# A change to a kernel

A Trainium2 kernel in raw Bass. Each change is traced through the code before it is run; then its result is given, and at the end why.

## The inputs

From the reference program:

~~~python
kernel_name = 'mk_dlrm_tower_d1_rec_r8_170c80'
~~~

The reference program's inputs, by name, type and shape:

~~~text
r_dense_t: float32 [512, 256]
ids: int32 [512, 26]
tbl_0: float32 [1250, 64]
tbl_1: float32 [12500, 64]
tbl_2: float32 [125000, 64]
tbl_3: float32 [12500, 64]
tbl_4: float32 [1250, 64]
tbl_5: float32 [1000, 64]
tbl_6: float32 [12500, 64]
tbl_7: float32 [1250, 64]
tbl_8: float32 [12500, 64]
tbl_9: float32 [125000, 64]
tbl_10: float32 [1000, 64]
tbl_11: float32 [1000, 64]
tbl_12: float32 [1250, 64]
tbl_13: float32 [12500, 64]
tbl_14: float32 [12500, 64]
tbl_15: float32 [12500, 64]
tbl_16: float32 [12500, 64]
tbl_17: float32 [1000, 64]
tbl_18: float32 [1000, 64]
tbl_19: float32 [1250, 64]
tbl_20: float32 [1000, 64]
tbl_21: float32 [125000, 64]
tbl_22: float32 [1000, 64]
tbl_23: float32 [1250, 64]
tbl_24: float32 [1000, 64]
tbl_25: float32 [1000, 64]
W_top1: float32 [768, 512]
b_top1: float32 [512]
W_top2: float32 [512, 256]
b_top2: float32 [256]
W_top3: float32 [256, 1]
L0_rec_Wd: float32 [128, 256]
L0_rec_gd: float32 [128]
L0_rec_bd: float32 [128]
L0_rec_Ws: float32 [128, 64]
L0_rec_gs: float32 [128]
L0_rec_bs: float32 [128]
L0_rec_Wsi: float32 [32, 26]
L0_rec_gsi: float32 [32]
L0_rec_bsi: float32 [32]
L0_rec_Wl: float32 [512, 528]
L0_rec_gl: float32 [512]
L0_rec_bl: float32 [512]
~~~

## The kernel

This version passes the check below.

~~~python
from contextlib import ExitStack
import concourse.bass as bass
from concourse import mybir
F32 = mybir.dt.float32
I32 = mybir.dt.int32
ALU = mybir.AluOpType
ACT = mybir.ActivationFunctionType
AX = mybir.AxisListType.X
P = 128
BATCH, NSP, DSP = 512, 26, 64
E, PROJ = 128, 32
FLIN, FOUT = 512, 384
DENSE, H1, H2 = 256, 512, 256
EPS = 1e-5
GS = 4
ROWS = GS * NSP
UG = 4
US = UG * GS
UNITS = BATCH // US
BU = 8
BS = BU * US
BLOCKS = BATCH // BS
PAIRS = BATCH * NSP // P // 2
SLOTS = PAIRS // BLOCKS
JQ = PROJ // 4
KD, KZ, K1, K2 = DENSE // P, FOUT // P, H1 // P, H2 // P
FC = FLIN // P
WL_PIECES = 4
SMALL = [0]
for width in (KD * E, 2 * E, 2 * E, GS * PROJ, GS * PROJ, ROWS + 1, P, K1 + 2 * K2 + 2 * KZ):
    SMALL.append(SMALL[-1] + width)
def pairs_until(m):
    return -(-(m * 2 * ROWS) // P)
def tower(nc, table, ids, small, rows, bs_rows, dense, wl, w1, w2, out):
    with ExitStack() as ctx:
        def sb(name, shape, dt=F32):
            return ctx.enter_context(nc.sbuf_tensor(name, shape, dt))
        def ps(name):
            return ctx.enter_context(nc.psum_tensor(name, [P, 512], F32))
        def sem(name):
            return ctx.enter_context(nc.semaphore(name))
        ids_sb = sb("ids_sb", [P, 2, 2 * PAIRS], I32)
        row_id = sb("row_id", [P, 2 * PAIRS], I32)
        small_sb = sb("small_sb", [P, SMALL[-1]])
        (wd_f, ws_sb, wsm_sb, wsi_sb, wsim_sb, gones_sb, eye_sb, cols_sb) = (
            small_sb[:, lo:hi] for lo, hi in zip(SMALL[:-1], SMALL[1:]))
        wd_sb = wd_f.rearrange("p (k e) -> p k e", k=KD)
        b1_c = cols_sb[:, 0:K1]
        b2_c = cols_sb[:, K1:K1 + K2]
        w3_c = cols_sb[:, K1 + K2:K1 + 2 * K2]
        gl_c = cols_sb[:, K1 + 2 * K2:K1 + 2 * K2 + KZ]
        bl_c = cols_sb[:, K1 + 2 * K2 + KZ:K1 + 2 * K2 + 2 * KZ]
        rows_sb = sb("rows_sb", [P, 3 * E + 2 * PROJ])
        gs_b, gd_b, bd_b = (rows_sb[:, n * E:(n + 1) * E] for n in range(3))
        gsi_b = rows_sb[:, 3 * E:3 * E + PROJ]
        bsi_b = rows_sb[:, 3 * E + PROJ:3 * E + 2 * PROJ]
        ones = sb("ones", [P, P])
        eps_c = sb("eps_c", [P, 1])
        means = sb("means", [P, 4])
        ws_c = sb("ws_c", [P, 2 * E])
        wsi_0 = sb("wsi_0", [ROWS, GS * PROJ])
        wsi_c = sb("wsi_c", [ROWS + 1, GS * PROJ])
        dense_sb = sb("dense_sb", [P, KD, BATCH])
        wl_sb = sb("wl_sb", [P, JQ, FLIN])
        wl_neg = sb("wl_neg", [P, FLIN])
        wl_mean = sb("wl_mean", [P, JQ])
        w1_sb = sb("w1_sb", [P, KZ + KD, H1])
        w2_sb = sb("w2_sb", [P, K1, H2])
        xstat = sb("xstat", [P, 4, 6])
        xmv = sb("xmv", [P, 4, 2])
        xsd = sb("xsd", [P, 4])
        xr = sb("xr", [P, 4])
        xn = sb("xn", [P, 4, E])
        xg = sb("xg", [P, 4, E])
        xb = sb("xb", [P, 4, E])
        xT = sb("xT", [P, BATCH])
        g_sb = sb("g_sb", [P, SLOTS, P])
        sT = sb("sT", [P, SLOTS * P])
        square = sb("square", [P, 2, UG, E])
        ssA = sb("ssA", [P, 2, UG])
        sdA = sb("sdA", [P, 2, UG])
        rA = sb("rA", [P, 2, UG])
        y1 = sb("y1", [ROWS + 1, 2, UG, E])
        sqB = sb("sqB", [P, 2, US * PROJ])
        ssB = sb("ssB", [P, 2, US])
        sdB = sb("sdB", [P, 2, US])
        rB = sb("rB", [P, 2, US])
        T = sb("T", [P, 2, US, 1 + PROJ])
        Zt = sb("Zt", [P, BLOCKS, JQ, BS])
        sqO = sb("sqO", [P, FC * BS])
        sdO = sb("sdO", [P, BS])
        rO = sb("rO", [P, BS])
        zn = sb("zn", [P, KZ, BS])
        zT = sb("zT", [P, KZ, BATCH])
        hd = sb("hd", [P, K1, BATCH])
        h1s = sb("h1s", [P, K1, BATCH])
        h1T = sb("h1T", [P, K1, BATCH])
        h2T = sb("h2T", [P, K2, BATCH])
        y_sb = sb("y_sb", [1, BATCH])
        psT, psZ = ps("psT"), ps("psZ")
        psW = [ps("psW0"), ps("psW1")]
        psS = [w[:, KZ * BS:(KZ + 1) * BS] for w in psW]
        psA = [ps("psA0"), ps("psA1")]
        psB = [ps("psB0"), ps("psB1")]
        psX = psW[0]
        psD = [psW[1], psW[0], psW[1], psW[0]]
        psH = [psA[0], psA[1], psB[0], psB[1]]
        psL = [psZ, psW[0]]
        psY = psT
        d_ids, d_small, d_rows, d_bs, d_dense, d_wl, d_w1d, d_w1, d_w2, d_out = (
            sem(n) for n in ("d_ids", "d_small", "d_rows", "d_bs", "d_dense", "d_wl", "d_w1d", "d_w1", "d_w2", "d_out"))
        gathered = [sem(f"gathered{n}") for n in range(SLOTS)]
        ids_added = sem("ids_added")
        prep = sem("prep")
        wsi_summed = sem("wsi_summed")
        x_mul, x_sd, x_tr = sem("x_mul"), sem("x_sd"), sem("x_tr")
        xT_ready = sem("xT_ready")
        wl_summed, wl_ready = sem("wl_summed"), sem("wl_ready")
        pair_transposed, sT_ready = sem("pair_transposed"), sem("sT_ready")
        A_done, A_summed, A_sd, A_recip, y1_ready = (sem(n) for n in ("A_done", "A_summed", "A_sd", "A_recip",
                                                                      "y1_ready"))
        B_done, B_squared, B_summed, B_sd, B_recip = (sem(n) for n in ("B_done", "B_squared", "B_summed", "B_sd",
                                                                       "B_recip"))
        T_normed, T_scaled, T_ready, x_in = (sem(n) for n in ("T_normed", "T_scaled", "T_ready", "x_in"))
        Z_done, Z_kept = sem("Z_done"), sem("Z_kept")
        W_done, W_squared, W_summed, W_sd, W_recip, W_normed, z_ready = (
            sem(n) for n in ("W_done", "W_squared", "W_summed", "W_sd", "W_recip", "W_normed", "z_ready"))
        h1_done, h1_ready, h2_done, h2_ready, y_done, y_ready = (
            sem(n) for n in ("h1_done", "h1_ready", "h2_done", "h2_ready", "y_done", "y_ready"))
        hd_done, hd_ready, h1_sum = sem("hd_done"), sem("hd_ready"), sem("h1_sum")
        WSI_0, WS_C, WSI_C, X_STAT, X_MV, X_R, X_N, X_G = range(6, 14)
        block = ctx.enter_context(nc.Block())
        @block.sync
        def _(sp):
            sp.dma_start(ids_sb[:, :, :], ids).then_inc(d_ids, 16)
            sp.dma_start(small_sb[:, :], small).then_inc(d_small, 16)
            sp.wait_ge(gathered[1], 32)
            sp.dma_start(w1_sb[:, KZ:, :], w1[:, KZ:, :]).then_inc(d_w1d, 16)
            for n in range(WL_PIECES):
                sp.wait_ge(gathered[2 + n], 32)
                if n:
                    sp.wait_ge(d_wl, 16 * n)
                js = slice(n * JQ // WL_PIECES, (n + 1) * JQ // WL_PIECES)
                sp.dma_start(wl_sb[:, js, :], wl[:, js, :]).then_inc(d_wl, 16)
            sp.wait_ge(gathered[2 + WL_PIECES], 32)
            sp.dma_start(w1_sb[:, 0:KZ, :], w1[:, 0:KZ, :]).then_inc(d_w1, 16)
            sp.wait_ge(gathered[SLOTS - 1], 32)
            sp.dma_start(w2_sb[:, :, :], w2).then_inc(d_w2, 16)
            sp.wait_ge(y_ready, 2)
            sp.dma_start(out.rearrange("b o -> o b"), y_sb[:, :]).then_inc(d_out, 16)
            sp.wait_ge(d_out, 16)
        @block.gpsimd
        def _(pool):
            pool.wait_ge(d_ids, 16)
            pool.tensor_tensor(row_id[:, :], ids_sb[:, 0, :], ids_sb[:, 1, :], ALU.add).then_inc(ids_added, 1)
            pool.wait_ge(ids_added, 1)
            for k in range(PAIRS):
                if k >= SLOTS:
                    pool.wait_ge(pair_transposed, k - SLOTS + 1)
                for h in range(2):
                    pool.indirect_dma_start(
                        g_sb[:, k % SLOTS, h * DSP:(h + 1) * DSP], None, table,
                        bass.IndirectOffsetOnAxis(row_id[:, 2 * k + h:2 * k + h + 1], 0),
                    ).then_inc(gathered[k % SLOTS], 16)
        @block.tensor
        def _(pe):
            def transposes(u, m):
                if u:
                    pe.wait_ge(sT_ready, u)
                for n, k in enumerate(range(pairs_until(m), pairs_until(m + 1))):
                    pe.wait_ge(gathered[k], 32 * (u // BU + 1))
                    pe.transpose(psT[:, n * P:(n + 1) * P], g_sb[:, k, :], eye_sb).then_inc(pair_transposed, 1)
            def project(u, m):
                pe.wait_ge(sT_ready, u + 1)
                if u >= 2:
                    pe.wait_ge(y1_ready, u - 1)
                for g in range(2):
                    mm = pe.matmul(psA[m % 2][0:ROWS, g * 2 * E:(g + 1) * 2 * E],
                                   sT[:, (2 * m + g) * ROWS:(2 * m + g + 1) * ROWS], ws_c[:, :],
                                   start=True, stop=True)
                mm.then_inc(A_done, 1)
            def mix(u, m):
                pe.wait_ge(y1_ready, u + 1)
                if u == 0:
                    pe.wait_ge(prep, WSI_C)
                    pe.wait_ge(d_bs, 16)
                if u >= 2:
                    pe.wait_ge(T_normed, u - 1)
                for g in range(UG):
                    mm = pe.matmul(psB[m % 2][:, g * P:(g + 1) * P], y1[:, m % 2, g, :], wsi_c[:, :],
                                   start=True, stop=True)
                mm.then_inc(B_done, 1)
            def inner(u, m):
                pe.wait_ge(T_ready, u + 1)
                pe.wait_ge(x_in, u + 1)
                if u >= 2:
                    pe.wait_ge(Z_kept, u - 1)
                for s in range(US):
                    mm = pe.matmul(psZ[(m % 2) * PROJ:(m % 2 + 1) * PROJ, s * PROJ:(s + 1) * PROJ],
                                   T[:, m % 2, s, 1:1 + PROJ], T[:, m % 2, s, 0:PROJ], start=True, stop=True)
                mm.then_inc(Z_done, 1)
            def linear(b, lo, hi, s0=0, s1=BS):
                if lo == 0:
                    pe.wait_ge(Z_kept, BU * b + s1 // US)
                    if b == 0:
                        pe.wait_ge(wl_ready, 1)
                        pe.wait_ge(hd_ready, K1)
                    elif b >= 2:
                        pe.wait_ge(W_normed, b - 1)
                for n in range(lo, hi):
                    f, j = n // JQ, n % JQ
                    mm = pe.matmul(psW[b % 2][:, f * BS + s0:f * BS + s1], wl_sb[:, j, f * P:(f + 1) * P],
                                   Zt[:, b, j, s0:s1], start=(j == 0), stop=(j == JQ - 1))
                if hi == FC * JQ and s1 == BS:
                    mm.then_inc(W_done, 1)
            def linear_sums(b):
                pe.wait_ge(W_squared, b + 1)
                for f in range(FC):
                    mm = pe.matmul(psS[b % 2], ones[:, :], sqO[:, f * BS:(f + 1) * BS],
                                   start=(f == 0), stop=(f == FC - 1))
                mm.then_inc(W_summed, 1)
            def dense_part(f, k):
                if f == 0 and k == 0:
                    pe.wait_ge(d_w1d, 16)
                if f == 1 and k == 0:
                    pe.wait_ge(prep, X_N)
                if f >= 2 and k == 0:
                    pe.wait_ge(hd_ready, f - 1)
                mm = pe.matmul(psD[f][:, :], w1_sb[:, KZ + k, f * P:(f + 1) * P], dense_sb[:, k, :],
                               start=(k == 0), stop=(k == KD - 1))
                if k == KD - 1:
                    mm.then_inc(hd_done, 1)
            def add_dense(f):
                pe.wait_ge(h1_sum, f + 1)
                pe.matmul(psH[f][:, BATCH - BS:BATCH], eye_sb, hd[:, f, BATCH - BS:BATCH], start=True, stop=False)
            def layer1(f, b0, b1):
                for k in range(KZ):
                    mm = pe.matmul(psH[f][:, b0 * BS:b1 * BS], w1_sb[:, k, f * P:(f + 1) * P],
                                   zT[:, k, b0 * BS:b1 * BS], start=(k == 0 and b1 < BLOCKS), stop=(k == KZ - 1))
                if b1 >= BLOCKS - 1:
                    mm.then_inc(h1_done, 1)
            def layer2(b0, b1):
                for k in range(K1):
                    pe.wait_ge(h1_ready, k + 1 + (K1 if b1 == BLOCKS else 0))
                    for f in range(K2):
                        mm = pe.matmul(psL[f][:, b0 * BS:b1 * BS], w2_sb[:, k, f * P:(f + 1) * P],
                                       h1T[:, k, b0 * BS:b1 * BS], start=(k == 0), stop=(k == K1 - 1))
                        if k == K1 - 1:
                            mm.then_inc(h2_done, 1)
            def output(b0, b1):
                if b1 == BLOCKS:
                    pe.wait_ge(y_ready, 1)
                for k in range(K2):
                    pe.wait_ge(h2_ready, (K2 if b1 == BLOCKS else 0) + k + 1)
                    mm = pe.matmul(psY[0:1, b0 * BS:b1 * BS], w3_c[:, k:k + 1], h2T[:, k, b0 * BS:b1 * BS],
                                   start=(k == 0), stop=(k == K2 - 1))
                mm.then_inc(y_done, 1)
            pe.wait_ge(d_dense, 16)
            pe.wait_ge(d_small, 16)
            for s in range(4):
                for k in range(KD):
                    mm = pe.matmul(psX[:, s * E:(s + 1) * E], dense_sb[:, k, s * P:(s + 1) * P],
                                   wd_sb[:, k, :], start=(k == 0), stop=(k == KD - 1))
            mm.then_inc(x_mul, 1)
            transposes(0, 0)
            pe.wait_ge(prep, WSI_0)
            pe.matmul(psZ[0:ROWS + 1, 0:GS * PROJ], gones_sb[0:ROWS, :], wsi_0[:, :], start=True,
                      stop=True).then_inc(wsi_summed, 1)
            pe.wait_ge(prep, WS_C)
            project(0, 0)
            def step(t):
                b, n = (t - 11) // BU, (t - 11) % BU
                if 0 <= t + 2 < UNITS:
                    transposes(t + 2, (t + 2) % BU)
                if b in (0, 1):
                    linear(b, 4 * n, 4 * n + 4)
                if b == 2 and n < 5:
                    ends = (0, 4, 8, 12, 20, FC * JQ)
                    linear(b, ends[n], ends[n + 1])
                if 0 <= t - 3 < UNITS:
                    inner(t - 3, (t - 3) % BU)
                if t == 2:
                    pe.wait_ge(x_tr, 1)
                    for s in range(4):
                        mm = pe.transpose(psZ[:, s * P:(s + 1) * P], xb[:, s, :], eye_sb)
                    mm.then_inc(x_tr, 1)
                if 0 <= t < UNITS:
                    mix(t, t % BU)
                if 0 <= t + 2 < UNITS:
                    project(t + 2, (t + 2) % BU)
                if b in (1, 2) and n == 1:
                    linear_sums(b - 1)
                if 2 <= t < 2 + K1 * KD:
                    dense_part((t - 2) // KD, (t - 2) % KD)
            for t in range(-1, UNITS):
                step(t)
            step(UNITS)
            linear(BLOCKS - 1, 0, FC * JQ, 0, BS // 2)
            step(UNITS + 1)
            linear_sums(2)
            pe.wait_ge(y1_ready, UNITS)
            pe.wait_ge(d_w1, 16)
            pe.wait_ge(z_ready, 2)
            layer1(0, 0, 2)
            layer1(1, 0, 2)
            step(UNITS + 2)
            linear(BLOCKS - 1, 0, FC * JQ, BS // 2, BS - US)
            pe.wait_ge(T_normed, UNITS)
            layer1(2, 0, 2)
            layer1(3, 0, 2)
            linear(BLOCKS - 1, 0, FC * JQ, BS - US, BS)
            pe.wait_ge(z_ready, 3)
            for f in range(K1):
                layer1(f, 2, 3)
            linear_sums(BLOCKS - 1)
            for f in range(K1):
                add_dense(f)
            pe.wait_ge(d_w2, 16)
            layer2(0, BLOCKS - 1)
            pe.wait_ge(z_ready, BLOCKS)
            for f in range(K1):
                layer1(f, BLOCKS - 1, BLOCKS)
            output(0, BLOCKS - 1)
            layer2(BLOCKS - 1, BLOCKS)
            output(BLOCKS - 1, BLOCKS)
        @block.scalar
        def _(act):
            def rows_out(u, m):
                lo, hi = pairs_until(m), pairs_until(m + 1)
                act.wait_ge(pair_transposed, SLOTS * (u // BU) + hi)
                if u >= BU:
                    act.wait_ge(A_done, u - BU + 2)
                act.activation(sT[:, lo * P:hi * P], psT[:, 0:(hi - lo) * P], ACT.Copy).then_inc(sT_ready, 1)
            def squares_a(u, m):
                act.wait_ge(A_done, u + 1)
                for g in range(UG):
                    last = act.activation(square[0:ROWS, m % 2, g, :], psA[m % 2][0:ROWS, g * E:(g + 1) * E], ACT.Square,
                                          accum_out=ssA[0:ROWS, m % 2, g:g + 1])
                last.then_inc(A_summed, 1)
            def deviation_a(u, m):
                act.wait_ge(A_summed, u + 1)
                if u >= 2:
                    act.wait_ge(A_recip, u - 1)
                act.activation(sdA[0:ROWS, m % 2, :], ssA[0:ROWS, m % 2, :], ACT.Sqrt, bias=eps_c[0:ROWS, :],
                               scale=1.0 / E).then_inc(A_sd, 1)
            def squares_b(u, m):
                act.wait_ge(B_done, u + 1)
                if u >= 2:
                    act.wait_ge(B_summed, u - 1)
                act.activation(sqB[:, m % 2, :], psB[m % 2][:, :], ACT.Square).then_inc(B_squared, 1)
            def deviation_b(u, m):
                act.wait_ge(B_summed, u + 1)
                if u >= 2:
                    act.wait_ge(B_recip, u - 1)
                act.activation(sdB[:, m % 2, :], ssB[:, m % 2, :], ACT.Sqrt, bias=eps_c[:, :],
                               scale=1.0 / PROJ).then_inc(B_sd, 1)
            def enter_x(u, m):
                if u >= 2:
                    act.wait_ge(Z_done, u - 1)
                if u == 0:
                    act.wait_ge(xT_ready, 1)
                act.activation(T[:, m % 2, :, 0:1], xT[:, u * US:(u + 1) * US].rearrange("p (s o) -> p s o", o=1),
                               ACT.Copy).then_inc(x_in, 1)
            def keep_z(u, m):
                act.wait_ge(Z_done, u + 1)
                src = psZ[(m % 2) * PROJ:(m % 2 + 1) * PROJ, :].rearrange("p (s q j) -> p s q j", s=US, j=JQ)
                for q in range(4):
                    dst = Zt[q * PROJ:(q + 1) * PROJ, u // BU, :, m * US:(m + 1) * US].rearrange("p j s -> p s j")
                    last = act.activation(dst, src[:, :, q, :], ACT.Copy)
                last.then_inc(Z_kept, 1)
            def sum_wl(j):
                act.wait_ge(d_wl, 16 * (j * WL_PIECES // JQ + 1))
                if j:
                    act.wait_ge(wl_summed, j)
                act.activation(wl_neg[:, :], wl_sb[:, j, :], ACT.Copy, scale=-1.0 / FLIN,
                               accum_out=wl_mean[:, j:j + 1]).then_inc(wl_summed, 1)
            def center_wl(j):
                act.wait_ge(wl_summed, j + 1)
                last = act.activation(wl_sb[:, j, :], wl_sb[:, j, :], ACT.Identity, bias=wl_mean[:, j:j + 1])
                if j == JQ - 1:
                    last.then_inc(wl_ready, 1)
            def squares_w(b):
                act.wait_ge(W_done, b + 1)
                if b >= 1:
                    act.wait_ge(W_summed, b)
                act.activation(sqO[:, :], psW[b % 2][:, :], ACT.Square).then_inc(W_squared, 1)
            def deviation_w(b):
                act.wait_ge(W_summed, b + 1)
                if b >= 1:
                    act.wait_ge(W_recip, b)
                act.activation(sdO[:, :], psS[b % 2], ACT.Sqrt, bias=eps_c[:, :],
                               scale=1.0 / FLIN).then_inc(W_sd, 1)
            def scale_z(b):
                act.wait_ge(W_normed, b + 1)
                for k in range(KZ):
                    last = act.activation(zT[:, k, b * BS:(b + 1) * BS], zn[:, k, :], ACT.Identity,
                                          bias=bl_c[:, k:k + 1], scale=gl_c[:, k:k + 1])
                last.then_inc(z_ready, 1)
            act.dma_start(dense_sb[:, :, :], dense).then_inc(d_dense, 16)
            act.dma_start(rows_sb[:, :], rows.broadcast_to([P, rows.shape[1]])).then_inc(d_rows, 16)
            act.dma_start(y1[ROWS:ROWS + 1, :, :, :], bs_rows).then_inc(d_bs, 16)
            rows_out(0, 0)
            act.wait_ge(prep, X_MV)
            act.activation(xsd[:, :], xmv[:, :, 1], ACT.Sqrt, bias=eps_c[:, :]).then_inc(x_sd, 1)
            def step(t):
                b, n = (t - 11) // BU, (t - 11) % BU
                if t + 2 < UNITS:
                    rows_out(t + 2, (t + 2) % BU)
                if 0 <= t + 1 < UNITS:
                    squares_a(t + 1, (t + 1) % BU)
                    deviation_a(t + 1, (t + 1) % BU)
                if 0 <= t - 3 < UNITS:
                    keep_z(t - 3, (t - 3) % BU)
                if 0 <= t - 1 < UNITS:
                    deviation_b(t - 1, (t - 1) % BU)
                if 0 <= t < UNITS:
                    squares_b(t, t % BU)
                if t == 2:
                    act.wait_ge(x_tr, 2)
                    act.activation(xT[:, :], psZ[:, :], ACT.Copy).then_inc(xT_ready, 1)
                if 0 <= t - 2 < UNITS:
                    enter_x(t - 2, (t - 2) % BU)
                if 2 <= t < 2 + JQ:
                    sum_wl(t - 2)
                if 3 <= t < 3 + JQ:
                    center_wl(t - 3)
                if t > 2 and (t - 2) % KD == 0 and (t - 2) // KD <= K1:
                    f = (t - 2) // KD - 1
                    act.wait_ge(hd_done, f + 1)
                    act.activation(hd[:, f, :], psD[f][:, :], ACT.Identity, bias=b1_c[:, f:f + 1]).then_inc(hd_ready, 1)
                if b in (1, 2) and n == 0:
                    squares_w(b - 1)
                if b in (1, 2) and n == 1:
                    deviation_w(b - 1)
                if b in (1, 2) and n == 2:
                    scale_z(b - 1)
                if t == UNITS:
                    squares_w(2)
                if t == UNITS + 1:
                    deviation_w(2)
            for t in range(-1, UNITS + 3):
                step(t)
            scale_z(2)
            for f in range(K1):
                act.wait_ge(h1_sum, f + 1)
                act.activation(h1T[:, f, 0:BATCH - BS], h1s[:, f, 0:BATCH - BS], ACT.Relu).then_inc(h1_ready, 1)
            squares_w(BLOCKS - 1)
            deviation_w(BLOCKS - 1)
            def relu2(s0, s1):
                for f in range(K2):
                    act.wait_ge(h2_done, (K2 if s0 else 0) + f + 1)
                    act.activation(h2T[:, f, s0:s1], psL[f][:, s0:s1], ACT.Relu,
                                   bias=b2_c[:, f:f + 1]).then_inc(h2_ready, 1)
            scale_z(BLOCKS - 1)
            relu2(0, BATCH - BS)
            for f in range(K1):
                act.wait_ge(h1_done, K1 + f + 1)
                act.activation(h1T[:, f, BATCH - BS:BATCH], psH[f][:, BATCH - BS:BATCH], ACT.Relu).then_inc(h1_ready, 1)
            relu2(BATCH - BS, BATCH)
        @block.vector
        def _(dve):
            def recip_a(u, m):
                dve.wait_ge(A_sd, u + 1)
                dve.reciprocal(rA[0:ROWS, m % 2, :], sdA[0:ROWS, m % 2, :]).then_inc(A_recip, 1)
            def norm_a(u, m):
                dve.wait_ge(A_recip, u + 1)
                if u >= 2:
                    dve.wait_ge(B_done, u - 1)
                for g in range(UG):
                    last = dve.scalar_tensor_tensor(
                        out=y1[0:ROWS, m % 2, g, :], in0=psA[m % 2][0:ROWS, g * E:(g + 1) * E],
                        scalar=rA[0:ROWS, m % 2, g:g + 1], in1=gs_b[0:ROWS, :], op0=ALU.mult, op1=ALU.mult)
                last.then_inc(y1_ready, 1)
            def sums_b(u, m):
                dve.wait_ge(B_squared, u + 1)
                dve.tensor_reduce(ssB[:, m % 2, :], sqB[:, m % 2, :].rearrange("p (s j) -> p s j", j=PROJ),
                                  AX, ALU.add).then_inc(B_summed, 1)
            def recip_b(u, m):
                dve.wait_ge(B_sd, u + 1)
                dve.reciprocal(rB[:, m % 2, :], sdB[:, m % 2, :]).then_inc(B_recip, 1)
            def norm_b(u, m):
                dve.wait_ge(B_recip, u + 1)
                if u >= 2:
                    dve.wait_ge(Z_done, u - 1)
                dve.tensor_tensor(T[:, m % 2, :, 1:], psB[m % 2][:, :].rearrange("p (s j) -> p s j", j=PROJ),
                                  rB[:, m % 2, :].rearrange("p (s o) -> p s o", o=1).broadcast_to([P, US, PROJ]),
                                  ALU.mult).then_inc(T_normed, 1)
            def scale_b(u, m):
                dve.wait_ge(T_normed, u + 1)
                dve.tensor_tensor(T[:, m % 2, :, 1:], T[:, m % 2, :, 1:],
                                  gsi_b.rearrange("p (o j) -> p o j", o=1).broadcast_to([P, US, PROJ]),
                                  ALU.mult).then_inc(T_scaled, 1)
            def shift_b(u, m):
                dve.wait_ge(T_scaled, u + 1)
                dve.tensor_tensor(T[:, m % 2, :, 1:], T[:, m % 2, :, 1:],
                                  bsi_b.rearrange("p (o j) -> p o j", o=1).broadcast_to([P, US, PROJ]),
                                  ALU.add).then_inc(T_ready, 1)
            def recip_w(b):
                dve.wait_ge(W_sd, b + 1)
                dve.reciprocal(rO[:, :], sdO[:, :]).then_inc(W_recip, 1)
            def norm_w(b):
                dve.wait_ge(W_recip, b + 1)
                if b >= 1:
                    dve.wait_ge(z_ready, b)
                dve.tensor_tensor(zn[:, :, :], psW[b % 2][:, 0:KZ * BS].rearrange("p (k s) -> p k s", k=KZ),
                                  rO[:, :].rearrange("p (o s) -> p o s", o=1).broadcast_to([P, KZ, BS]),
                                  ALU.mult).then_inc(W_normed, 1)
            dve.memset(eps_c[:, :], EPS).then_inc(prep, 1)
            dve.memset(ones[:, :], 1.0).then_inc(prep, 1)
            dve.wait_ge(d_small, 16)
            dve.tensor_reduce(means[0:ROWS, 0:1], wsi_sb[0:ROWS, :], AX, ALU.add).then_inc(prep, 1)
            dve.tensor_reduce(means[:, 1:2], ws_sb, AX, ALU.add).then_inc(prep, 1)
            dve.wait_ge(prep, 4)
            dve.tensor_scalar(means[0:ROWS, 2:3], means[0:ROWS, 0:1], -1.0 / PROJ, None, ALU.mult)
            dve.tensor_scalar(means[:, 3:4], means[:, 1:2], -1.0 / E, None, ALU.mult).then_inc(prep, 1)
            dve.wait_ge(prep, 5)
            dve.scalar_tensor_tensor(out=wsi_0[:, :], in0=wsim_sb[0:ROWS, :], scalar=means[0:ROWS, 2:3],
                                     in1=wsi_sb[0:ROWS, :], op0=ALU.mult, op1=ALU.add).then_inc(prep, 1)
            dve.scalar_tensor_tensor(out=ws_c[:, :], in0=wsm_sb, scalar=means[:, 3:4],
                                     in1=ws_sb, op0=ALU.mult, op1=ALU.add).then_inc(prep, 1)
            dve.wait_ge(wsi_summed, 1)
            dve.tensor_copy(wsi_c[:, :], psZ[0:ROWS + 1, 0:GS * PROJ]).then_inc(prep, 1)
            dve.wait_ge(x_mul, 1)
            for s in range(4):
                last = dve.bn_stats(xstat[:, s, :], psX[:, s * E:(s + 1) * E])
            last.then_inc(prep, 1)
            dve.wait_ge(prep, X_STAT)
            for s in range(4):
                last = dve.bn_aggr(xmv[:, s, :], xstat[:, s, :])
            last.then_inc(prep, 1)
            dve.wait_ge(d_rows, 16)
            def norm_x():
                dve.wait_ge(x_sd, 1)
                dve.reciprocal(xr[:, :], xsd[:, :]).then_inc(prep, 1)
                dve.wait_ge(prep, X_R)
                for s in range(4):
                    last = dve.tensor_scalar(xn[:, s, :], psX[:, s * E:(s + 1) * E], xmv[:, s, 0:1], xr[:, s:s + 1],
                                             ALU.subtract, ALU.mult)
                last.then_inc(prep, 1)
            def scale_x():
                dve.wait_ge(prep, X_N)
                dve.tensor_tensor(xg[:, :, :], xn[:, :, :],
                                  gd_b.rearrange("p (o e) -> p o e", o=1).broadcast_to([P, 4, E]),
                                  ALU.mult).then_inc(prep, 1)
                dve.wait_ge(prep, X_G)
                dve.tensor_tensor(xb[:, :, :], xg[:, :, :],
                                  bd_b.rearrange("p (o e) -> p o e", o=1).broadcast_to([P, 4, E]),
                                  ALU.add).then_inc(x_tr, 1)
            def step(t):
                if 0 <= t - 2 < UNITS:
                    norm_b(t - 2, (t - 2) % BU)
                if 0 <= t < UNITS:
                    recip_a(t, t % BU)
                    norm_a(t, t % BU)
                if 0 <= t - 2 < UNITS:
                    scale_b(t - 2, (t - 2) % BU)
                if 0 <= t - 1 < UNITS:
                    sums_b(t - 1, (t - 1) % BU)
                if 0 <= t - 2 < UNITS:
                    shift_b(t - 2, (t - 2) % BU)
                if 0 <= t - 1 < UNITS:
                    recip_b(t - 1, (t - 1) % BU)
                if t == 0:
                    norm_x()
                if t == 1:
                    scale_x()
                b, n = (t - 11) // BU, (t - 11) % BU
                if b in (1, 2) and n == 2:
                    recip_w(b - 1)
                    norm_w(b - 1)
            for t in range(0, UNITS + 2):
                step(t)
            recip_w(2)
            norm_w(2)
            for f in range(K1):
                dve.wait_ge(h1_done, f + 1)
                dve.tensor_tensor(h1s[:, f, 0:BATCH - BS], psH[f][:, 0:BATCH - BS], hd[:, f, 0:BATCH - BS],
                                  ALU.add).then_inc(h1_sum, 1)
            recip_w(BLOCKS - 1)
            norm_w(BLOCKS - 1)
            for n, (s0, s1) in enumerate(((0, BATCH - BS), (BATCH - BS, BATCH))):
                dve.wait_ge(y_done, n + 1)
                dve.tensor_copy(y_sb[:, s0:s1], psY[0:1, s0:s1]).then_inc(y_ready, 1)
def kernel(**inputs):
    import numpy as np
    import concourse.bacc as bacc
    from concourse.bass_utils import run_bass_kernel_spmd
    x = {k: np.asarray(v) for k, v in inputs.items()}
    tables = [x[f"tbl_{n}"] for n in range(NSP)]
    def chunks(a):
        return np.ascontiguousarray(a.reshape(-1, 2, ROWS).transpose(1, 0, 2).reshape(2, PAIRS, P)
                                    .transpose(2, 1, 0).reshape(P, 2 * PAIRS))
    def on_partitions(a):
        return np.ascontiguousarray(a.reshape(-1, P, a.shape[1]).transpose(1, 0, 2))
    def diagonal(a, n):
        d = np.zeros((n, a.shape[0], n, a.shape[1]), a.dtype)
        for i in range(n):
            d[i, :, i, :] = a
        return d.reshape(n * a.shape[0], n * a.shape[1])
    starts = np.cumsum([0] + [t.shape[0] for t in tables[:-1]]).astype(np.int32)
    gather_ones = np.eye(ROWS, ROWS + 1, dtype=np.float32)
    gather_ones[:, ROWS] = 1.0
    q, i, j = np.meshgrid(np.arange(4), np.arange(1, PROJ + 1), np.arange(JQ), indexing="ij")
    j = q * JQ + j
    pairs = PROJ * (PROJ + 1) // 2
    at = np.where(i > j, i * (i - 1) // 2 + j, pairs).reshape(P, JQ)
    wl = x["L0_rec_Wl"].T
    wl = np.concatenate([wl, np.zeros((1, FLIN), wl.dtype)])[at]
    w1 = x["W_top1"]
    cols = np.concatenate([x["b_top1"].reshape(K1, P), x["b_top2"].reshape(K2, P), x["W_top3"].reshape(K2, P),
                           x["L0_rec_gl"][:FOUT].reshape(KZ, P), x["L0_rec_bl"][:FOUT].reshape(KZ, P)]).T
    def full(a):
        return np.concatenate([a, np.zeros((P - a.shape[0], a.shape[1]), a.dtype)])
    arrays = {
        "table": np.concatenate(tables, axis=0),
        "ids": np.stack([chunks(x["ids"]), chunks(np.broadcast_to(starts, (BATCH, NSP)))], axis=1),
        "small": np.concatenate([full(a) for a in (
            on_partitions(x["L0_rec_Wd"].T).reshape(P, KD * E),
            diagonal(x["L0_rec_Ws"].T, 2), diagonal(np.ones((DSP, E), np.float32), 2),
            diagonal(x["L0_rec_Wsi"].T, GS), diagonal(np.ones((NSP, PROJ), np.float32), GS),
            gather_ones, np.eye(P, dtype=np.float32), cols)], axis=1),
        "rows": np.concatenate([x[f"L0_rec_{n}"] for n in ("gs", "gd", "bd", "gsi", "bsi")])[None, :],
        "bs_rows": np.ascontiguousarray(np.broadcast_to(x["L0_rec_bs"], (1, 2, UG, E))),
        "dense": on_partitions(x["r_dense_t"].T),
        "wl": wl,
        "w1": on_partitions(np.concatenate([w1[:FOUT], w1[FLIN:]])),
        "w2": on_partitions(x["W_top2"]),
    }
    nc = bacc.Bacc("TRN2", target_bir_lowering=False, num_devices=1)
    args = [nc.dram_tensor(f"in_{n}", a.shape, mybir.dt.from_np(a.dtype), kind="ExternalInput").ap()
            for n, a in arrays.items()]
    out = nc.dram_tensor("out_y", (BATCH, 1), F32, kind="ExternalOutput").ap()
    tower(nc, *args, out)
    r = run_bass_kernel_spmd(nc, [{f"in_{n}": a for n, a in arrays.items()}], core_ids=[0])
    return r.results[0]["out_y"]
~~~

## The check

Each version is built for the chip and then run in the instruction-level simulator with its race detector on. The run must end, and the outputs must be finite and agree with the reference within bounds. A version can fail by a data race, a semaphore race, a deadlock, NaN or inf, wrong values, a read of memory that it has not written, or a refusal by the build. The simulator fills memory that was never written with NaN and refuses most reads of bytes that still belong to an earlier tile. The race detector takes semaphore waits and drains, with what follows from them, as order. Queue order serves between TensorE's matmuls and transposes, except in the row-tile case below; on another engine it does not order a compute instruction's write after an earlier compute instruction's read, whatever the distance. It also counts as data races, when nothing orders them, two engines on one PSUM bank and 32-partition quadrant, reads included; two matmuls from different row tiles of one tiling mode into one bank and quadrant; and two Pool instructions in which different Q7 cores both read or both write the same 16 partitions, the cores being counted from each operand's start partition. A wait on an engine's compute instruction covers its earlier compute instructions. Most reads of SBUF or PSUM bytes last written under another tensor's name are refused, padding included.

## Change 1, to the kernel above

~~~diff
--- before.py
+++ after.py
@@ -93,7 +93,6 @@
         zn = sb("zn", [P, KZ, BS])
         zT = sb("zT", [P, KZ, BATCH])
         hd = sb("hd", [P, K1, BATCH])
-        h1s = sb("h1s", [P, K1, BATCH])
         h1T = sb("h1T", [P, K1, BATCH])
         h2T = sb("h2T", [P, K2, BATCH])
         y_sb = sb("y_sb", [1, BATCH])
@@ -104,9 +103,7 @@
         psB = [ps("psB0"), ps("psB1")]
         psX = psW[0]
         psD = [psW[1], psW[0], psW[1], psW[0]]
-        psH = [psA[0], psA[1], psB[0], psB[1]]
-        psL = [psZ, psW[0]]
-        psY = psT
+        psH = [psW[0], psW[1], psA[0], psA[1]]
         d_ids, d_small, d_rows, d_bs, d_dense, d_wl, d_w1d, d_w1, d_w2, d_out = (
             sem(n) for n in ("d_ids", "d_small", "d_rows", "d_bs", "d_dense", "d_wl", "d_w1d", "d_w1", "d_w2", "d_out"))
         gathered = [sem(f"gathered{n}") for n in range(SLOTS)]
@@ -125,9 +122,9 @@
         Z_done, Z_kept = sem("Z_done"), sem("Z_kept")
         W_done, W_squared, W_summed, W_sd, W_recip, W_normed, z_ready = (
             sem(n) for n in ("W_done", "W_squared", "W_summed", "W_sd", "W_recip", "W_normed", "z_ready"))
-        h1_done, h1_ready, h2_done, h2_ready, y_done, y_ready = (
-            sem(n) for n in ("h1_done", "h1_ready", "h2_done", "h2_ready", "y_done", "y_ready"))
-        hd_done, hd_ready, h1_sum = sem("hd_done"), sem("hd_ready"), sem("h1_sum")
+        h1_done, h1_ready, h2_done, h2_ready, y_done, y_copied = (
+            sem(n) for n in ("h1_done", "h1_ready", "h2_done", "h2_ready", "y_done", "y_copied"))
+        hd_done, hd_ready = sem("hd_done"), sem("hd_ready")
         WSI_0, WS_C, WSI_C, X_STAT, X_MV, X_R, X_N, X_G = range(6, 14)
         block = ctx.enter_context(nc.Block())
         @block.sync
@@ -146,7 +143,7 @@
             sp.dma_start(w1_sb[:, 0:KZ, :], w1[:, 0:KZ, :]).then_inc(d_w1, 16)
             sp.wait_ge(gathered[SLOTS - 1], 32)
             sp.dma_start(w2_sb[:, :, :], w2).then_inc(d_w2, 16)
-            sp.wait_ge(y_ready, 2)
+            sp.wait_ge(y_copied, BLOCKS)
             sp.dma_start(out.rearrange("b o -> o b"), y_sb[:, :]).then_inc(d_out, 16)
             sp.wait_ge(d_out, 16)
         @block.gpsimd
@@ -205,8 +202,8 @@
                     if b == 0:
                         pe.wait_ge(wl_ready, 1)
                         pe.wait_ge(hd_ready, K1)
-                    elif b >= 2:
-                        pe.wait_ge(W_normed, b - 1)
+                    if b >= 2:
+                        pe.wait_ge(y_copied, b - 1)
                 for n in range(lo, hi):
                     f, j = n // JQ, n % JQ
                     mm = pe.matmul(psW[b % 2][:, f * BS + s0:f * BS + s1], wl_sb[:, j, f * P:(f + 1) * P],
@@ -230,29 +227,34 @@
                                start=(k == 0), stop=(k == KD - 1))
                 if k == KD - 1:
                     mm.then_inc(hd_done, 1)
-            def add_dense(f):
-                pe.wait_ge(h1_sum, f + 1)
-                pe.matmul(psH[f][:, BATCH - BS:BATCH], eye_sb, hd[:, f, BATCH - BS:BATCH], start=True, stop=False)
-            def layer1(f, b0, b1):
-                for k in range(KZ):
-                    mm = pe.matmul(psH[f][:, b0 * BS:b1 * BS], w1_sb[:, k, f * P:(f + 1) * P],
-                                   zT[:, k, b0 * BS:b1 * BS], start=(k == 0 and b1 < BLOCKS), stop=(k == KZ - 1))
-                if b1 >= BLOCKS - 1:
+            def layer1(b, lo, hi):
+                if lo == 0:
+                    pe.wait_ge(z_ready, b + 1)
+                    if b == 0:
+                        pe.wait_ge(d_w1, 16)
+                    if b == 2:
+                        pe.wait_ge(y1_ready, UNITS)
+                for f in range(lo, hi):
+                    pe.matmul(psH[b][:, f * BS:(f + 1) * BS], eye_sb, hd[:, f, b * BS:(b + 1) * BS],
+                              start=True, stop=False)
+                    for k in range(KZ):
+                        mm = pe.matmul(psH[b][:, f * BS:(f + 1) * BS], w1_sb[:, k, f * P:(f + 1) * P],
+                                       zT[:, k, b * BS:(b + 1) * BS], start=False, stop=(k == KZ - 1))
+                if hi == K1:
                     mm.then_inc(h1_done, 1)
-            def layer2(b0, b1):
-                for k in range(K1):
-                    pe.wait_ge(h1_ready, k + 1 + (K1 if b1 == BLOCKS else 0))
-                    for f in range(K2):
-                        mm = pe.matmul(psL[f][:, b0 * BS:b1 * BS], w2_sb[:, k, f * P:(f + 1) * P],
-                                       h1T[:, k, b0 * BS:b1 * BS], start=(k == 0), stop=(k == K1 - 1))
-                        if k == K1 - 1:
-                            mm.then_inc(h2_done, 1)
-            def output(b0, b1):
-                if b1 == BLOCKS:
-                    pe.wait_ge(y_ready, 1)
+            def layer2(b):
+                pe.wait_ge(h1_ready, b + 1)
+                if b == 0:
+                    pe.wait_ge(d_w2, 16)
+                for f in range(K2):
+                    for k in range(K1):
+                        mm = pe.matmul(psH[b][:, f * BS:(f + 1) * BS], w2_sb[:, k, f * P:(f + 1) * P],
+                                       h1T[:, k, b * BS:(b + 1) * BS], start=(k == 0), stop=(k == K1 - 1))
+                mm.then_inc(h2_done, 1)
+            def output(b):
+                pe.wait_ge(h2_ready, b + 1)
                 for k in range(K2):
-                    pe.wait_ge(h2_ready, (K2 if b1 == BLOCKS else 0) + k + 1)
-                    mm = pe.matmul(psY[0:1, b0 * BS:b1 * BS], w3_c[:, k:k + 1], h2T[:, k, b0 * BS:b1 * BS],
+                    mm = pe.matmul(psH[b][0:1, K2 * BS:(K2 + 1) * BS], w3_c[:, k:k + 1], h2T[:, k, b * BS:(b + 1) * BS],
                                    start=(k == 0), stop=(k == K2 - 1))
                 mm.then_inc(y_done, 1)
             pe.wait_ge(d_dense, 16)
@@ -275,8 +277,10 @@
                 if b in (0, 1):
                     linear(b, 4 * n, 4 * n + 4)
                 if b == 2 and n < 5:
-                    ends = (0, 4, 8, 12, 20, FC * JQ)
+                    ends = (0, 4, 8, 12, 22, FC * JQ)
                     linear(b, ends[n], ends[n + 1])
+                if t == 31:
+                    layer1(1, 0, 2)
                 if 0 <= t - 3 < UNITS:
                     inner(t - 3, (t - 3) % BU)
                 if t == 2:
@@ -288,41 +292,33 @@
                     mix(t, t % BU)
                 if 0 <= t + 2 < UNITS:
                     project(t + 2, (t + 2) % BU)
+                if t in (22, 23):
+                    layer1(0, K1 // 2 * (t - 22), K1 // 2 * (t - 21))
+                if t == 24:
+                    layer2(0)
+                if t == 25:
+                    output(0)
                 if b in (1, 2) and n == 1:
                     linear_sums(b - 1)
                 if 2 <= t < 2 + K1 * KD:
                     dense_part((t - 2) // KD, (t - 2) % KD)
             for t in range(-1, UNITS):
                 step(t)
+            linear_sums(2)
             step(UNITS)
-            linear(BLOCKS - 1, 0, FC * JQ, 0, BS // 2)
+            layer1(1, 2, K1)
             step(UNITS + 1)
-            linear_sums(2)
-            pe.wait_ge(y1_ready, UNITS)
-            pe.wait_ge(d_w1, 16)
-            pe.wait_ge(z_ready, 2)
-            layer1(0, 0, 2)
-            layer1(1, 0, 2)
+            layer2(1)
+            layer1(2, 0, K1)
+            output(1)
             step(UNITS + 2)
-            linear(BLOCKS - 1, 0, FC * JQ, BS // 2, BS - US)
-            pe.wait_ge(T_normed, UNITS)
-            layer1(2, 0, 2)
-            layer1(3, 0, 2)
-            linear(BLOCKS - 1, 0, FC * JQ, BS - US, BS)
-            pe.wait_ge(z_ready, 3)
-            for f in range(K1):
-                layer1(f, 2, 3)
+            layer2(2)
+            linear(BLOCKS - 1, 0, FC * JQ)
+            output(2)
             linear_sums(BLOCKS - 1)
-            for f in range(K1):
-                add_dense(f)
-            pe.wait_ge(d_w2, 16)
-            layer2(0, BLOCKS - 1)
-            pe.wait_ge(z_ready, BLOCKS)
-            for f in range(K1):
-                layer1(f, BLOCKS - 1, BLOCKS)
-            output(0, BLOCKS - 1)
-            layer2(BLOCKS - 1, BLOCKS)
-            output(BLOCKS - 1, BLOCKS)
+            layer1(BLOCKS - 1, 0, K1)
+            layer2(BLOCKS - 1)
+            output(BLOCKS - 1)
         @block.scalar
         def _(act):
             def rows_out(u, m):
@@ -400,15 +396,27 @@
             act.dma_start(rows_sb[:, :], rows.broadcast_to([P, rows.shape[1]])).then_inc(d_rows, 16)
             act.dma_start(y1[ROWS:ROWS + 1, :, :, :], bs_rows).then_inc(d_bs, 16)
             rows_out(0, 0)
-            act.wait_ge(prep, X_MV)
-            act.activation(xsd[:, :], xmv[:, :, 1], ACT.Sqrt, bias=eps_c[:, :]).then_inc(x_sd, 1)
+            def relu1(b):
+                act.wait_ge(h1_done, b + 1)
+                act.activation(h1T[:, :, b * BS:(b + 1) * BS],
+                               psH[b][:, :].rearrange("p (k s) -> p k s", k=K1), ACT.Relu).then_inc(h1_ready, 1)
+            def relu2(b):
+                act.wait_ge(h2_done, b + 1)
+                for f in range(K2):
+                    last = act.activation(h2T[:, f, b * BS:(b + 1) * BS], psH[b][:, f * BS:(f + 1) * BS], ACT.Relu,
+                                          bias=b2_c[:, f:f + 1])
+                last.then_inc(h2_ready, 1)
             def step(t):
                 b, n = (t - 11) // BU, (t - 11) % BU
-                if t + 2 < UNITS:
+                if 0 <= t and t + 2 < UNITS:
                     rows_out(t + 2, (t + 2) % BU)
                 if 0 <= t + 1 < UNITS:
                     squares_a(t + 1, (t + 1) % BU)
                     deviation_a(t + 1, (t + 1) % BU)
+                if t == -1:
+                    act.wait_ge(prep, X_MV)
+                    act.activation(xsd[:, :], xmv[:, :, 1], ACT.Sqrt, bias=eps_c[:, :]).then_inc(x_sd, 1)
+                    rows_out(1, 1)
                 if 0 <= t - 3 < UNITS:
                     keep_z(t - 3, (t - 3) % BU)
                 if 0 <= t - 1 < UNITS:
@@ -434,29 +442,27 @@
                     deviation_w(b - 1)
                 if b in (1, 2) and n == 2:
                     scale_z(b - 1)
-                if t == UNITS:
+                if t == 23:
+                    relu1(0)
+                if t == 24:
+                    relu2(0)
+                if t == UNITS - 1:
                     squares_w(2)
-                if t == UNITS + 1:
                     deviation_w(2)
-            for t in range(-1, UNITS + 3):
+            for t in range(-1, UNITS + 1):
                 step(t)
+            relu1(1)
             scale_z(2)
-            for f in range(K1):
-                act.wait_ge(h1_sum, f + 1)
-                act.activation(h1T[:, f, 0:BATCH - BS], h1s[:, f, 0:BATCH - BS], ACT.Relu).then_inc(h1_ready, 1)
+            step(UNITS + 1)
+            relu2(1)
+            relu1(2)
+            step(UNITS + 2)
+            relu2(2)
             squares_w(BLOCKS - 1)
             deviation_w(BLOCKS - 1)
-            def relu2(s0, s1):
-                for f in range(K2):
-                    act.wait_ge(h2_done, (K2 if s0 else 0) + f + 1)
-                    act.activation(h2T[:, f, s0:s1], psL[f][:, s0:s1], ACT.Relu,
-                                   bias=b2_c[:, f:f + 1]).then_inc(h2_ready, 1)
             scale_z(BLOCKS - 1)
-            relu2(0, BATCH - BS)
-            for f in range(K1):
-                act.wait_ge(h1_done, K1 + f + 1)
-                act.activation(h1T[:, f, BATCH - BS:BATCH], psH[f][:, BATCH - BS:BATCH], ACT.Relu).then_inc(h1_ready, 1)
-            relu2(BATCH - BS, BATCH)
+            relu1(BLOCKS - 1)
+            relu2(BLOCKS - 1)
         @block.vector
         def _(dve):
             def recip_a(u, m):
@@ -568,19 +574,22 @@
                 if b in (1, 2) and n == 2:
                     recip_w(b - 1)
                     norm_w(b - 1)
-            for t in range(0, UNITS + 2):
+            def copy_y(b):
+                dve.wait_ge(y_done, b + 1)
+                dve.tensor_copy(y_sb[:, b * BS:(b + 1) * BS],
+                                psH[b][0:1, K2 * BS:(K2 + 1) * BS]).then_inc(y_copied, 1)
+            for t in range(0, UNITS + 1):
                 step(t)
+                if t == 26:
+                    copy_y(0)
             recip_w(2)
             norm_w(2)
-            for f in range(K1):
-                dve.wait_ge(h1_done, f + 1)
-                dve.tensor_tensor(h1s[:, f, 0:BATCH - BS], psH[f][:, 0:BATCH - BS], hd[:, f, 0:BATCH - BS],
-                                  ALU.add).then_inc(h1_sum, 1)
+            step(UNITS + 1)
+            copy_y(1)
+            copy_y(2)
             recip_w(BLOCKS - 1)
             norm_w(BLOCKS - 1)
-            for n, (s0, s1) in enumerate(((0, BATCH - BS), (BATCH - BS, BATCH))):
-                dve.wait_ge(y_done, n + 1)
-                dve.tensor_copy(y_sb[:, s0:s1], psY[0:1, s0:s1]).then_inc(y_ready, 1)
+            copy_y(BLOCKS - 1)
 def kernel(**inputs):
     import numpy as np
     import concourse.bacc as bacc
~~~

### Trace

1. Hunks in diff order.
   - `h1s` is dropped.
   - `psH` becomes `[psW[0], psW[1], psA[0], psA[1]]`, indexed by block. `psL` and `psY` go.
   - `y_ready` becomes `y_copied`; `h1_sum` goes. SP waits for `y_copied` 4.
   - `linear` for b>=2 waits `y_copied >= b-1` instead of `W_normed`.
   - `layer1`, `layer2` and `output` work per block in `psH[b]`.
   - PE step gains `layer1(1,0,2)` at t=31, `layer1(0,..)` at 22 and 23, `layer2(0)` at 24, `output(0)` at 25. The tail is rewritten.
   - ACT: `xsd` and `rows_out(1,1)` move behind `deviation_a(0)`. New `relu1`/`relu2`; `squares_w(2)` and `deviation_w(2)` at t=31; new tail.
   - DVE: `copy_y`, new tail.

2. Constants: UNITS=32, BU=8, BS=128, BLOCKS=4, K1=4, K2=2, KZ=3, FC=4, JQ=8. Leftover names: `psL`, `psY`, `h1s`, `h1_sum` and `y_ready` have no remaining user, since SP, `layer2`, `add_dense`, `output`, `relu2` and the ACT and DVE tails are all replaced or dropped.

3. ACT start. `deviation_a(0)` reads `eps_c`, and the old `act.wait_ge(prep, X_MV)` in front of it is gone. Is the memset still ordered? `squares_a(0)` waits `A_done` 1. `project(0,0)` follows `pe.wait_ge(prep, WS_C)`, which is 7. The DVE increments are eps 1, ones 2, means 3 and 4, scalars 5, wsi_0 6, ws_c 7, so the memset is covered through PE. Closed.

4. Does the new start deadlock? PE `project(0)` needs only `sT_ready` 1, from `rows_out(0,0)`. Then `transposes(1)` runs, and `project(1)` waits `sT_ready` 2. ACT gets there after A_done 1, `A_summed` 1, and `X_MV`. DVE reaches `X_MV` from `wsi_summed` and `x_mul`, both issued by PE before `project(0)`. DVE step 0 wants `A_sd` 1 and `x_sd` 1, both given. `rows_out(2)` comes in ACT t=0. Each unit's `rows_out` still appears once.

5. Block 0 in psW0. `linear(0)` runs t=11..18, `squares_w(0)` at 19, `linear_sums(0)` and `deviation_w(0)` at 20, `norm_w(0)` and `scale_z(0)` at 21. `layer1(0,0,2)` at t=22 waits `z_ready` 1, which follows `W_normed` 1 and so the last DVE read of psW0. The sqrt read precedes it on ACT. `hd` was waited for with `hd_ready, K1` in `linear(0)`, and `w1_sb[:, 0:KZ]` with `d_w1`.

6. Flags. Each f opens with the `eye_sb` matmul `start=True, stop=False`, then three k with `start=False`. By the Trainium skill's PSUM page the first matmul clears the bits of the whole bank and not its data. Does that hurt another open group? In `layer1(b)` the groups run one after another; f=0's is complete when f=1 starts, and the later matmuls touch only f=1's columns. For `linear(2)`, f=2 covers n=16..23 and is cut at 22 between t=30 and t=31. Between them PE writes psZ, psB and possibly psA (never psW0): `linear_sums(1)` was at 28 in psW1. Group intact. `layer1(1,0,2)` and `(1,2,4)` cut between f=1 and f=2, harmless.

7. Rest of block 0. `relu1(0)` at ACT t=23 waits `h1_done` 1; PE must first pass `project(25)`, which needs `sT_ready` 26 (ACT t=23, `rows_out` first) and `y1_ready` 24 (DVE step 23, `A_sd` 24 from ACT t=22). Met. `layer2(0)` overwrites psW0 columns 0:256 after `h1_ready` 1. `relu2(0)` at ACT t=24 waits `h2_done` 1; `project(26)` ahead of it needs `rows_out(26)`, first in that ACT step. `output(0)` writes partition 0, columns 256:384, after `h2_ready` 1. `copy_y(0)` follows DVE step 26, with `y_done` 1 from PE t=25.

8. `linear(2)` at t=27 waits `Z_kept` 24 (`keep_z(23)`, ACT t=26) and `y_copied` 1. DVE step 26 needs `B_sd` 26 from ACT t=26, which needs `Z_done` 24 from `inner(23)` at PE t=26. All precede PE t=27. The removed `W_normed` wait is implied by block 0's `z_ready`.

9. Block 1 in psW1: `linear(1)` t=19..26, squares 27, sums and sqrt 28, `norm_w(1)` and `scale_z(1)` 29. `layer1(1,0,2)` at PE t=31 waits `z_ready` 2. Met, readers finished.

10. Turn of t=31. ACT waits at the end for `W_done` 3 (PE `linear` in t=31), then `deviation_w(2)` waits `W_summed` 3. PE must finish `inner(28)` and `mix(31)`; `T_normed` 30 and `y1_ready` 32 come from DVE step 31, whose needs `B_sd` 30 and `A_sd` 32 are from ACT t=30. Then `linear_sums(2)`. No cycle. `W_recip` 2 was given at DVE step 29.

11. Tail by engine.
    - PE: step 32 (`inner(29)`), `layer1(1,2,4)`, step 33, `layer2(1)`, `layer1(2)`, `output(1)`, step 34, `layer2(2)`, `linear(3)`, `output(2)`, sums 3, `layer1(3)`, `layer2(3)`, `output(3)`.
    - ACT: step 32, `relu1(1)`, `scale_z(2)`, step 33, `relu2(1)`, `relu1(2)`, step 34, `relu2(2)`, squares and sqrt 3, `scale_z(3)`, `relu1(3)`, `relu2(3)`.
    - DVE: step 32, recip and norm 2, step 33, `copy_y(1)`, `copy_y(2)`, recip and norm 3, `copy_y(3)`.
    
    `inner(29)` has `T_ready` 30 and `x_in` 30 from t=31. ACT `keep_z(29)` gets `Z_done` 30, then `B_sd` 32 frees DVE step 32. `norm_w(2)` gives `W_normed` 3, hence `z_ready` 3. `inner(30)` has `T_ready` 31 from DVE step 32 and `x_in` 31 from ACT step 32. `layer2(1)` needs `h1_ready` 2, given. `relu2(1)` needs `h2_done` 2, `relu1(2)` `h1_done` 3: both before `output(1)`'s successor. `inner(31)` needs `T_ready` 32 from DVE step 33, `x_in` 32 and `Z_kept` 30 from ACT step 33. `linear(3)` needs `Z_kept` 32 (ACT step 34) and `y_copied` 2 (`copy_y(1)`, `y_done` 2). The remaining waits are a plain chain to `y_copied` 4.

12. psA0 under `layer1(2)`: `y1_ready` 32 covers `norm_a(31)` and earlier ones, and through `A_sd` the ACT squares. psA1 under `layer1(3)` falls under the same earlier wait. psA0 then sees `relu1(2)` before `layer2(2)` (`h1_ready` 3), `relu2(2)` before `output(2)` (`h2_ready` 3), and `copy_y(2)` while PE is in psW1 or psA1. `linear(3)` enters psW1 after `copy_y(1)`. No two engines share a bank unordered.

13. Same-engine reuse, where queue order does not serve. `rO`: `recip_w(2)` rewrites what `norm_w(1)` read; it waits `W_sd` 3, from ACT t=31 after `scale_z(1)` waited `W_normed` 2. `recip_w(3)` follows `scale_z(2)` likewise. `rB`: `recip_b(31)` waits `B_sd` 32, after `keep_z(29)`, whose `inner(29)` needed `T_ready` 30. `zn`: waits `z_ready` b. `sqO`: waits `W_summed` b. `h1T`, `h2T`, `y_sb` are written once per block.

14. Operands. `relu1` reads [128,4,128] of one bank into a like shape of `h1T`. All new matmuls contract over 128 partitions, so no row tiles differ. `b1` is in `hd` and `b2` in `relu2`, so values hold.

15. Weighing. No fault found. The riskiest new access is `linear(2)`/`linear(3)` rewriting psW0/psW1 after the output head; `pe.wait_ge(y_copied, b - 1)` closes it. The forecast is a pass.

Verdict before the run: it passes the check (chance of passing: 93 in 100).

### Result

The version passed the check.

## Why change 1 passed

A near version deadlocked:

~~~text
DeadlockException: Deadlock detected!
simulate(): machine quiescent with 26 timeline(s) still parked — deadlock:
  Core 0: ACT waits for PE, PE waits for DVE, DVE waits for ACT.
  Core 0: ACT is stuck at I-2497 (Activation, kernel.py:365): Z_done (Sem148) is 24 and must be >= 25. PE I-1434 (Matmult, kernel.py:196) would add 1, but comes 20 instructions after I-1412, where PE is 
~~~

From that version to this one:

~~~diff
--- before.py
+++ after.py
@@ -293,9 +293,9 @@
                 if 0 <= t + 2 < UNITS:
                     project(t + 2, (t + 2) % BU)
-                if 23 <= t < 27:
-                    layer1(0, t - 23, t - 22)
-                if t == 28:
+                if t in (22, 23):
+                    layer1(0, K1 // 2 * (t - 22), K1 // 2 * (t - 21))
+                if t == 24:
                     layer2(0)
-                if t == 29:
+                if t == 25:
                     output(0)
                 if b in (1, 2) and n == 1:
@@ -443,7 +443,7 @@
                 if b in (1, 2) and n == 2:
                     scale_z(b - 1)
-                if t == 27:
+                if t == 23:
                     relu1(0)
-                if t == 28:
+                if t == 24:
                     relu2(0)
                 if t == UNITS - 1:
@@ -581,5 +581,5 @@
             for t in range(0, UNITS + 1):
                 step(t)
-                if t == 29:
+                if t == 26:
                     copy_y(0)
             recip_w(2)
~~~

The riskiest place is the opening wait of `linear(2)`, which reuses psW0 after the block 0 output head: `pe.wait_ge(y_copied, b - 1)` at PE t=27 needs `y_copied` 1. In this version `layer1(0)` runs at t=22 and 23, `layer2(0)` at 24, `output(0)` at 25, and DVE runs `copy_y(0)` after step 26. Every wait on that path is met by PE work up to t=26: DVE step 26 needs `B_sd` 26 from ACT t=26, and that ACT step first needs `Z_done` 24 from `inner(23)` at PE t=26.

The near version put `layer2(0)` at t=28, `output(0)` at t=29 and `copy_y(0)` after DVE step 29. PE then waits at t=27 for a copy whose `y_done` comes only from its own later t=29. The message fits. ACT wants `Z_done` 25 for `keep_z(24)`, which `inner(24)` raises behind that wait. The 20 instructions fit matmuls of `linear` plus the waits and the 16 matmuls of `inner`. That I-1412 is this wait is likely; the cut message does not name it. The late `relu1(0)` at ACT t=27 stood behind the same `keep_z(24)`. The deciding rule comes from the code: an engine's in-order stream cannot wait on something that its own later instruction must start.

The trace in hindsight. The forecast was right. Step 8 decided it, with step 7: `y_copied` 1 is reachable before PE t=27, because DVE step 26 needs nothing from PE beyond t=26. One number in step 11 is false: "`Z_kept` 30 from ACT step 33". `keep_z(29)`, which raises it to 30, runs in ACT step 32, as `keep_z(t - 3, ...)` shows; step 33 raises it to 31. The value arrives earlier than stated, so the conclusion stands. The pass settles the doubts over the t=31 turn and the tail order for the simulator; a chip was not run. No step rested on left-out lines.

To carry over. When a bank is reused in a software pipeline behind a wait on a later consumer, check that the whole chain to that increment, on every engine, needs nothing that the waiting engine issues only behind that wait.
